# A change to a kernel

A Trainium2 kernel in raw Bass. Each change is traced through the code before it is run; then its result is given, and at the end why.

## The inputs

From the reference program:

~~~python
kernel_name = 'mk_sandwich_d1_jaxref_r4_72d827'
_drawn_inputs = setup_inputs
def setup_inputs(seed: int=0):
    np.random.seed(seed)
    _w = jnp.asarray
    def _L0_attn_setup():
        import jax, jax.numpy as jnp
        import numpy as np
        D_MODEL = 256
        NUM_HEADS = 16
        D_H = D_MODEL // NUM_HEADS
        BATCH, SEQ = (4, 512)
        key = jax.random.key(seed)
        kx, kq, kk, kv, ko = jax.random.split(key, 5)
        sigma = (2.0 / (D_MODEL + D_MODEL)) ** 0.5
        def trunc(k):
            return jax.random.truncated_normal(k, -3.0, 3.0, (D_MODEL, D_MODEL), dtype=jnp.float32) * sigma
        return {'x': jax.random.normal(kx, (BATCH, SEQ, D_MODEL), dtype=jnp.float32), 'Wq': trunc(kq), 'Wk': trunc(kk), 'Wv': trunc(kv), 'Wo': trunc(ko)}
    _L0_attn_in = _L0_attn_setup()
    def _L0_ffn_setup():
        import jax, jax.numpy as jnp
        import numpy as np
        ALPHA = 1.702
        LIMIT = 7.0
        TOP_K = 2
        key = jax.random.key(seed)
        ks = jax.random.split(key, 4)
        B, S, H, E, I = (2, 256, 256, 8, 512)
        return {'hidden_states': jax.random.normal(ks[0], (B, S, H), jnp.float32), 'router_weight': jax.random.normal(ks[1], (E, H), jnp.float32), 'router_bias': jnp.zeros((E,), jnp.float32), 'gate_up_proj': jax.random.normal(ks[2], (E, H, 2 * I), jnp.float32) * 0.02, 'gate_up_bias': jnp.zeros((E, 2 * I), jnp.float32), 'down_proj': jax.random.normal(ks[3], (E, I, H), jnp.float32) * 0.02, 'down_bias': jnp.zeros((E, H), jnp.float32)}
    _L0_ffn_in = _L0_ffn_setup()
    _d = {'L0_attn_x': _L0_attn_in['x'], 'L0_attn_Wq': _L0_attn_in['Wq'], 'L0_attn_Wk': _L0_attn_in['Wk'], 'L0_attn_Wv': _L0_attn_in['Wv'], 'L0_attn_Wo': _L0_attn_in['Wo'], 'L0_ffn_router_weight': _L0_ffn_in['router_weight'], 'L0_ffn_router_bias': _L0_ffn_in['router_bias'], 'L0_ffn_gate_up_proj': _L0_ffn_in['gate_up_proj'], 'L0_ffn_gate_up_bias': _L0_ffn_in['gate_up_bias'], 'L0_ffn_down_proj': _L0_ffn_in['down_proj'], 'L0_ffn_down_bias': _L0_ffn_in['down_bias']}
    _x0 = _d['L0_attn_x']
    _d['L0_attn_x'] = jax.random.normal(jax.random.fold_in(jax.random.key(seed), 1), (8, 1024, 256), dtype=_x0.dtype)
    del _x0
    return _d
def setup_inputs(seed=0):
    import zlib
    import numpy as np
    out = dict(_drawn_inputs(seed))
    spreads = {'L0_ffn_router_bias': (0.0, 0.486),
     'L0_ffn_gate_up_bias': (0.0, 0.1),
     'L0_ffn_down_bias': (0.0, 0.1)}
    factors = {}
    for name, (base, spread) in spreads.items():
        noise = np.random.default_rng([zlib.crc32(name.encode()), seed]).standard_normal(out[name].shape)
        drawn = base * np.exp(spread * noise) if base else spread * noise
        out[name] = jnp.asarray(drawn.astype(out[name].dtype))
    for name, factor in factors.items():
        out[name] = (out[name] * factor).astype(out[name].dtype)
    return out
~~~

## The kernel

This version passes the check below. Parts that the changes do not touch are left out, as marked.

~~~python
from contextlib import ExitStack
import concourse.bass as bass
from concourse import mybir
ALU = mybir.AluOpType
ACT = mybir.ActivationFunctionType
AX = mybir.AxisListType
F32 = mybir.dt.float32
BF16 = mybir.dt.bfloat16
I32 = mybir.dt.int32
U32 = mybir.dt.uint32
P = 128
QUAD = 32
B, S, D = 8, 1024, 256
T = B * S
H, DH = 16, 16
KT = D // P
HALF = 512
NB = HALF // P
SB = S // P
PARTS = 3
E, I = 8, 512
TOPK = 2
KI = I // P
EPS = 1e-5
# ... lines 25 to 29 left out
ROW = D + 5
REGION = T + P
TILES = T * TOPK // P + E
DUMMY = E * REGION
SPARE = 12
ENTRIES = TILES + 4
# ... lines 36 to 48 left out
def first_stage(nc, x, wq_t, wk_t, wv_t, qk_parts, v_aug, consts):
    STORES = 4 * PARTS + 1
    STEPS = 2 * B
    ident = consts["ident"]
    with ExitStack() as ctx:
        def sb(name, shape, dt=F32):
            return ctx.enter_context(nc.sbuf_tensor(name, shape, dt))
        def sem(name):
            return ctx.enter_context(nc.semaphore(name))
        w_qk = sb("w_qk", [P, KT, 2 * D])
        w_v = sb("w_v", [P, KT, D])
        xin = sb("xin", [P, 2, NB, D])
        xn = sb("xn", [P, 2, NB, D])
        stats = sb("a_stats", [P, NB, 6])
        pad = sb("a_pad", [P, 1])
        mv = sb("a_mv", [P, NB, 2])
        var = sb("a_var", [P, NB])
        rstd = sb("a_rstd", [P, NB])
# ... lines 67 to 73 left out
        weights_in = sem("weights_in")
        x_in = [sem(f"x_in{u}") for u in range(2)]
        stats_ready, mv_ready, var_ready, rstd_ready = (sem("a_" + n) for n in ("stats", "mv", "var", "rstd"))
# ... lines 77 to 79 left out
        out_done = [sem(f"a_out{u}") for u in range(2)]
# ... lines 81 to 85 left out
        def _(sp):
# ... lines 87 to 91 left out
            def store(b, u):
                sp.wait_ge(part3, b * 8 + 4 * u + 4 + 2)
                for z in range(PARTS):
                    for m in range(4):
                        sp.dma_start(qk_t[b, u, z, m // 2, m % 2], parts[:, u, z, m]).then_inc(out_done[u], 16)
                sp.wait_ge(v_ready, b * 2 + u + 2)
                sp.dma_start(v_t[b, u], vout[:, u].rearrange("p h c d -> p h (c d)")).then_inc(out_done[u], 16)
# ... lines 99 to 141 left out
        def _(act):
# ... lines 143 to 158 left out
            def values(n, u):
                act.wait_ge(v_ps, n + 1)
                act.activation(vout[:, u, :, :, 0:DH], ps_v[:].rearrange("p c (h d) -> p h c d", d=DH),
                               ACT.Copy).then_inc(v_ready, 1)
# ... lines 163 to 175 left out
        def _(pool):
            def root(n):
                pool.wait_ge(mv_ready, n + 1)
                pool.tensor_tensor(var[:], mv[:, :, 1], consts["eps"], ALU.add).then_inc(var_ready, 1)
                pool.wait_ge(var_ready, n + 1)
                pool.tensor_tensor(rstd[:], var[:], consts["power"], ALU.pow).then_inc(rstd_ready, 1)
            def third(n, u):
                for m in range(4):
                    pool.wait_ge(part2, n * 4 + m + 1)
                    pool.tensor_tensor(parts[:, u, 2, m], rest[:, m % 2], parts[:, u, 1, m],
                                       ALU.subtract).then_inc(part3, 1)
            pool.sem_inc(part3, 2)
# ... lines 188 to 196 left out
        def _(pe):
# ... lines 198 to 219 left out
            pe.wait_ge(weights_in, 48)
# ... lines 221 to 223 left out
            with pe.Fori(0, B - 1) as b:
                for u in range(2):
                    n = b * 2 + 1 + u
                    q_and_k(n, 1 - u)
                    turn_over(n + 1, u)
# ... lines 229 to 235 stand in the diff
    EXPC = [(j, q0 := max(j * P, bank * HALF), (bank + 1) * HALF - q0)
            for bank in range(2) for j in range(SB) if j * P < (bank + 1) * HALF]
    NM, NE = len(MAXC), len(EXPC)
    RS, RE, RP, RJ = 3, 3, 16, 4
    HIGH_AT = 7
# ... lines 241 to 245 left out
    with ExitStack() as ctx:
        def sb(name, shape, dt=F32):
            return ctx.enter_context(nc.sbuf_tensor(name, shape, dt))
        def sem(name):
            return ctx.enter_context(nc.semaphore(name))
# ... lines 251 to 253 left out
        cmax = sb("cmax", [P, 2, NM])
        rmax = sb("rmax", [P, 2, SB])
        mpart = sb("mpart", [P, 2, SB], BF16)
        mrow = sb("mrow", [2 * SB, P], BF16)
        pw = sb("pw", [P, RP, HALF])
# ... lines 259 to 264 stand in the diff
        loads = [sem(f"loads{s}") for s in range(SETS * 4)]
        rows_in = [sem(f"rows_in{s}") for s in range(SETS * 4)]
        ones, carried = sem("b_ones"), sem("b_carried")
        s_scores, s_cmax = sem("s_scores"), sem("s_cmax")
        s_rmax, s_mhi, s_mlo = sem("s_rmax"), sem("s_mhi"), sem("s_mlo")
# ... lines 270 to 275 stand in the diff
        first_bank = sum(q0 < HALF for j, q0, w in EXPC)
        first_out, second_out = 11, 5
        def head(i, u, d):
            far = u * 4 + d
            return far % (SETS * 4), i + far // (SETS * 4)
        block = ctx.enter_context(nc.Block())
        @block.sync
        def _(sp):
            def load(n, slot):
                at = 0
                for z, often in ((0, 3), (1, 2), (2, 1)):
                    rows = slice(at, at + often * DH)
                    sp.dma_start(qs[rows, slot], qk_parts[n, 0, z:z + 1].broadcast_to([often, DH, S])).then_inc(loads[slot], 16)
                    sp.dma_start(ks[rows, slot], qk_parts[n, 1, 0:often]).then_inc(loads[slot], 16)
                    at += often * DH
                sp.dma_start(vs[:, slot], v_aug[n]).then_inc(loads[slot], 16)
            def turn(i, u, refill=True):
# ... lines 293 to 295 left out
                sp.dma_start(o_t[quad], ot[:]).then_inc(o_out, 16)
                if refill:
                    for d in range(4):
                        load((quad + SETS) * 4 + d, u * 4 + d)
            for n in range(SETS * 4):
                load(n, n)
            with sp.Fori(0, LOOP - 1) as i:
                for u in range(SETS):
                    turn(i, u)
            for quad in range((LOOP - 1) * SETS, QUADS):
                turn(quad // SETS, quad % SETS, refill=quad + SETS < QUADS)
            sp.wait_ge(o_out, (QUADS + 1) * 16)
        @block.gpsimd
        def _(pool):
            def rows(n, slot):
                pool.wait_ge(rows_sb, n + 1)
# ... lines 312 to 317 stand in the diff
            pool.wait_ge(ones, 1)
            def low(n, par):
                pool.wait_ge(s_mhi, n + 1)
                pool.tensor_tensor(mpart[:, 1], rmax[:, par], mpart[:, 0], ALU.subtract).then_inc(s_mlo, 1)
            def cut(quad, k):
# ... lines 323 to 351 left out
        def _(dve):
            for k in range(2):
                dve.sem_inc(o_copied[k], 1)
            dve.sem_inc(o_out, 16)
            def maxima(h, par, rows=True, left=None, then=None):
                for c, (i, k0, w) in enumerate(MAXC):
# ... lines 358 to 364 left out
                    if k0 + w == (i + 1) * P:
# ... lines 366 to 368 left out
                        dve.tensor_tensor_reduce(summed[:, n % RJ, 0:w], ps_s[:, c % RS, 0:w], after[:, HALF - w:HALF], 1.0, LOWEST,
                                                 ALU.add, ALU.max, dst).then_inc(s_cmax, 1)
# ... lines 371 to 376 left out
            def second_bank_out(quad):
                dve.wait_ge(pv_done, (quad + 1) * NE + RP // 4)
                dve.tensor_copy(ot[:, HALF:S], ps_o[:, HALF:S]).then_inc(o_copied[1], 1)
            def turn(i, u, heads=4, first=False):
# ... lines 381 to 386 left out
                def first_bank_out(c=first_out):
                    if c == first_out:
                        dve.wait_ge(pv_done, quad * NE + first_bank + RP // 4)
                        dve.wait_ge(o_out, quad * 16 + 16)
                        dve.tensor_copy(ot[:, 0:HALF], ps_o[:, 0:HALF]).then_inc(o_copied[0], 1)
# ... lines 392 to 397 left out
                if 0 < heads < 4:
                    dve.wait_ge(rows_ps, HEADS)
                    slot, times = head(i, u, AHEAD + heads - 2)
                    dve.wait_ge(rows_in[slot], (times + 1) * 16)
                    dve.tensor_copy(mrow[:], rows_tile).then_inc(rows_sb, 1)
            for h in range(AHEAD):
                maxima(h, h % 2, rows=(h > 0), left=(rows_in[h - 2], 16) if h >= 2 else None)
# ... lines 405 to 407 left out
                    turn(i, u)
            for quad in range((LOOP - 1) * SETS + 1, QUADS):
                turn(quad // SETS, quad % SETS, heads=max(0, min(4, HEADS - quad * 4 - AHEAD)))
            second_bank_out(QUADS - 1)
        @block.scalar
# ... lines 413 to 418 stand in the diff
            def turn(i, u, heads=4):
                quad = i * SETS + u
                for c, (j, q0, w) in enumerate(EXPC):
                    act.wait_ge(pv_done, quad * NE + c + 1)
                    for s in range(4):
# ... lines 424 to 429 left out
                        act.activation(pw[:, g % RP, 0:w], ps_e[:, g % RE, 0:w], ACT.Exp, scale=SCALE).then_inc(e_done, 1)
            for h in range(AHEAD - 1):
                if h > 0:
                    act.wait_ge(rows_ps, h)
                high(h, h % 2)
            for turns in (range(0, E), range(E, LOOP)):
# ... lines 436 to 441 stand in the diff
                turn(quad // SETS, quad % SETS, heads=max(0, min(4, HEADS - quad * 4 - AHEAD)))
        @block.tensor
        def _(pe):
            pe.sem_inc(pv_done, RP // 4)
            def max_scores(h, slot, c, first=False):
# ... lines 447 to 453 left out
                if c == TURN_AT and not first:
                    pe.wait_ge(s_mlo, h)
                    pe.wait_ge(s_cmax, h * NM + TURN_AT + 2 - RS)
                    pe.transpose(rows_tile, mpart[:].rearrange("p z i -> p (z i)"), ident_b).then_inc(rows_ps, 1)
# ... lines 458 to 463 left out
            def weigh(quad, u, c):
# ... lines 465 to 467 left out
                if c in DIAGONAL:
                    pe.wait_ge(cut_done, quad * ND + DIAGONAL.index(c) + 1)
# ... lines 470 to 475 left out
            def turn(i, u, heads=4, more=True, first=False):
                quad = i * SETS + u
                for c in range(NE):
                    for s in range(4):
# ... lines 480 to 485 left out
                        elif d == heads and m == TURN_AT and 0 < heads < 4:
                            pe.wait_ge(s_mlo, HEADS)
                            pe.transpose(rows_tile, mpart[:].rearrange("p z i -> p (z i)"), ident_b).then_inc(rows_ps, 1)
                        if c + 1 < NE:
                            exp_scores(quad, u * 4 + s, c + 1, s)
                        elif more:
                            slot, times = head(i, u, 4 + s)
                            pe.wait_ge(rows_in[slot], (times + 1) * 16)
# ... lines 494 to 503 left out
            for s in range(4):
                pe.wait_ge(rows_in[s], 16)
# ... lines 506 to 513 left out
class Marks:
    def __init__(self, sem, start):
        self.sem, self.start, self.n = sem, start, 0
    def on(self, instruction):
        instruction.then_inc(self.sem, 1)
        self.n += 1
    def wait(self, engine):
        engine.wait_ge(self.sem, self.start + self.n)
def output_stage(nc, x, o_t, rden, wo_t, router_t, router_bias, x1, xs, consts, kept, biases_of, biases, biases_in):
    STEPS = 2 * B
    CHAIN_A, CHAIN_B = 2, 14
    FIRST = 5
    base, table, expert_f = kept
    b_gu, b_dn = biases
    iota_e = consts["iota_e"]
    with ExitStack() as ctx:
        def sb(name, shape, dt=F32):
            return ctx.enter_context(nc.sbuf_tensor(name, shape, dt))
        def sem(name):
            return ctx.enter_context(nc.semaphore(name))
# ... lines 534 to 539 left out
        on = sb("on", [P, KT, HALF])
        xin = sb("c_xin", [P, 2, NB, D])
        minus = sb("c_minus", [P, NB])
        y = sb("c_y", [P, NB, D])
        x1_sb = sb("x1_sb", [P, 2, NB, D])
        h = sb("c_h", [P, 2, NB, ROW])
        h_t = sb("h_t", [P, KT, HALF])
        stats = sb("c_stats", [P, 2, NB, 6])
        mv = sb("c_mv", [P, 2, NB, 2])
        var = sb("c_var", [P, 2, NB])
        rstd = sb("c_rstd", [P, 2, NB])
        pad = sb("c_pad", [P, 16])
# ... lines 552 to 565 left out
        zeros = sb("zeros", [P, NB, ROW])
# ... lines 567 to 580 left out
        weights_in, rd_ready = sem("c_weights_in"), sem("c_rd_ready")
# ... lines 582 to 585 left out
        on_ready, w_ps, mv_ready, var_ready, rstd_ready, x1_ready, h_ready, h_free = (sem("c_" + n) for n in (
# ... lines 587 to 598 left out
        x1_v = x1.rearrange("(b u c p) d -> b u p c d", b=B, u=2, p=P)
# ... lines 600 to 603 left out
        def _(sp):
            for k in range(2):
                sp.dma_start(den[:, k * HALF:(k + 1) * HALF], den_v[:, k * HALF:(k + 1) * HALF]).then_inc(den_in[k], 16)
            sp.dma_start(w_o[:], wo_t.rearrange("(k p) n -> p k n", p=P)).then_inc(weights_in, 16)
            sp.dma_start(w_r[:], router_t.rearrange("(k p) n -> p k n", p=P)).then_inc(weights_in, 16)
            sp.dma_start(bias_r[:], router_bias.rearrange("(a e) -> a e", a=1).broadcast_to([P, E])).then_inc(weights_in, 16)
            def load(b, u):
                for t in range(KT):
                    sp.dma_start(o_in[:, u, t], o_v[b, u, t, 0]).then_inc(loads[u], 16)
            def load_rden(b, u):
                for t in range(KT):
                    sp.dma_start(rd_in[:, u, t], rd_v[b, u, t].unsqueeze(1).broadcast_to([H // KT, DH, HALF])).then_inc(loads[u], 16)
            def load_x(b, u):
                sp.dma_start(xin[:, u], x_v[b, u]).then_inc(x_loads[u], 16)
            def store(b, u):
                sp.wait_ge(x1_ready, b * 2 + u + 1)
                sp.dma_start(x1_v[b, u], x1_sb[:, u]).then_inc(stored[u], 16)
# ... lines 621 to 623 left out
            for u in range(2):
                sp.wait_ge(rd_ready, u + 1)
                sp.dma_start(rden[:, u * HALF:(u + 1) * HALF], den[:, u * HALF:(u + 1) * HALF]).then_inc(rd_out[u], 16)
# ... lines 627 to 630 left out
            sp.dma_start(b_gu[:].rearrange("p e m -> p (e m)"), biases_of[0]).then_inc(biases_in, 16)
            sp.dma_start(b_dn[:].rearrange("p e d -> p (e d)"),
                         biases_of[1].rearrange("(a e) d -> a (e d)", a=1).broadcast_to([P, E * D])).then_inc(biases_in, 16)
# ... lines 634 to 642 left out
            for k in range(SPARE // NB):
                sp.dma_start(xs[DUMMY + k * NB * P:DUMMY + (k + 1) * NB * P, :].rearrange("(c p) d -> p c d", p=P),
                             zeros[:]).then_inc(zeros_out, 16)
            sp.wait_ge(zero_at_ready, 1)
            for u in range(2):
                sp.wait_ge(scattered[u], B * NB * TOPK * 16)
            for e in range(E):
                row = sp.value_load(zero_at[0:1, e:e + 1], min_val=0, max_val=E * REGION - P)
                sp.dma_start(xs[bass.ds(row, P), :], zeros[:, 0]).then_inc(zeros_out, 16)
            for u in range(2):
                sp.wait_ge(stored[u], (B + 1) * 16)
            sp.wait_ge(zeros_out, (E + SPARE // NB) * 16)
        @block.vector
        def _(dve):
            dve.memset(sel[:, NB], 0.0)
            for e in range(E):
                last = dve.memset(base[:, e:e + 1], float(e * REGION))
            last.then_inc(base_set, 1)
            dve.memset(zeros[:], 0.0).then_inc(zeroed, 1)
            for u in range(2):
                dve.sem_inc(stored[u], 16)
            for k in range(2):
                dve.wait_ge(den_in[k], 16)
                dve.reciprocal(den[:, k * HALF:(k + 1) * HALF], den[:, k * HALF:(k + 1) * HALF]).then_inc(rd_ready, 1)
# ... lines 667 to 673 stand in the diff
                dve.wait_ge(loads[u], (b + 1) * 4 * 16)
                dve.tensor_tensor(on[:], o_in[:, u], rd_in[:, u], ALU.mult).then_inc(on_ready, 1)
            def moments(mark, src, k):
                for c in range(NB):
                    last = dve.bn_stats(stats[:, k, c], src(c))
                mark.on(last)
                mark.wait(dve)
                dve.memset(pad[:, k:k + 1], 0.0)
                for c in range(NB):
                    last = dve.bn_aggr(mv[:, k, c], stats[:, k, c])
                last.then_inc(mv_ready, 1)
            def choose(n, mark):
                dve.wait_ge(r_ps, n + 1)
                mark.on(dve.tensor_tensor(logits[:], ps_rv, bias_r[:].unsqueeze(1).broadcast_to([P, NB, E]), ALU.add))
                mark.wait(dve)
# ... lines 689 to 692 left out
                mark.wait(dve)
                dve.tensor_tensor(diff[:], top[:], top[:, :, 0:1].broadcast_to([P, NB, E]), ALU.subtract).then_inc(ex_in, 1)
# ... lines 695 to 697 left out
                mark.wait(dve)
                mark.on(dve.tensor_copy(at_f[:], top_at[:, :, 0:TOPK]))
                mark.wait(dve)
                for k in range(TOPK):
                    last = dve.tensor_tensor(hot[:, :, k], iota_e.unsqueeze(1).broadcast_to([P, NB, E]),
                                             at_f[:, :, k:k + 1].broadcast_to([P, NB, E]), ALU.is_equal)
                mark.on(last)
                mark.wait(dve)
                dve.tensor_tensor(sel[:, 0:NB], hot[:, :, 0], hot[:, :, 1], ALU.add).then_inc(sel_ready, 1)
            def place(n, u, mark):
                dve.wait_ge(ex_ready, n + 1)
                mark.on(dve.reduce_sum(total[:], ex[:], AX.X))
                mark.wait(dve)
                mark.on(dve.reciprocal(rtotal[:], total[:]))
                mark.wait(dve)
# ... lines 713 to 719 stand in the diff
                mark.on(dve.tensor_tensor(base, base, ps_k[:, NB * E:(NB + 1) * E], ALU.add))
                for k in range(TOPK):
                    last = dve.tensor_tensor(prod[:, :, k], hot[:, :, k], pos[:], ALU.mult)
                mark.on(last)
                mark.wait(dve)
                mark.on(dve.reduce_sum(slot_f[:].rearrange("p c k -> p (c k)"), prod[:].rearrange("p c k e -> p (c k) e"), AX.X))
                mark.wait(dve)
                dve.tensor_copy(slot_i[:, u], slot_f[:].rearrange("p c k -> p (c k)")).then_inc(slots_ready, 1)
            def turn(n, u, ahead=None, before=True):
                a, r = Marks(chain_a, n * CHAIN_A), Marks(chain_b, (n - 1) * CHAIN_B)
                dve.wait_ge(w_ps, n + 1)
                moments(a, lambda c: ps_w[:, u, c], 0)
                dve.wait_ge(mv_ready, n * 2 + 1)
                dve.tensor_scalar(minus[:], mv[:, 0, :, 0], -1.0, None, ALU.mult).then_inc(minus_ready, 1)
# ... lines 734 to 736 left out
                dve.wait_ge(rstd_ready, n * 2 + 1)
# ... lines 738 to 749 left out
                dve.wait_ge(rstd_ready, n * 2 + 2)
# ... lines 751 to 763 left out
            dve.wait_ge(chain_b, STEPS * CHAIN_B)
# ... lines 765 to 767 left out
            mark.wait(dve)
            mark.on(dve.tensor_tensor(above[:], count[:].unsqueeze(2).broadcast_to([P, E, T // P]),
                                      consts["tile_at"][:, 0:T // P].unsqueeze(1).broadcast_to([P, E, T // P]), ALU.is_gt))
            mark.wait(dve)
            mark.on(dve.reduce_sum(n_tiles[:], above[:], AX.X))
            mark.wait(dve)
# ... lines 774 to 776 left out
            mark.wait(dve)
            mark.on(dve.reduce_sum(ends[:], upto[:], AX.X))
            mark.wait(dve)
            mark.on(dve.tensor_tensor(past[:], ends[:].unsqueeze(1).broadcast_to([P, ENTRIES, E]),
                                      consts["tile"].unsqueeze(2).broadcast_to([P, ENTRIES, E]), ALU.is_le))
            mark.wait(dve)
            mark.on(dve.tensor_tensor(moved[:], past[:], step[:].unsqueeze(1).broadcast_to([P, ENTRIES, E]), ALU.mult))
            mark.on(dve.reduce_sum(entry[:, 1], past[:], AX.X))
            mark.wait(dve)
# ... lines 786 to 812 left out
        def _(pool):
            def root(n, k):
# ... lines 815 to 817 left out
                pool.tensor_tensor(rstd[:, k], var[:, k], consts["power"], ALU.pow).then_inc(rstd_ready, 1)
            def scatter(n, u, half):
                if half == 0:
                    pool.wait_ge(slots_ready, n + 1)
                    pool.tensor_tensor(pad[:, 4 + u:5 + u], consts["row"], consts["row"], ALU.add)
                for k in (range(FIRST), range(FIRST, NB * TOPK))[half]:
                    pool.indirect_dma_start(out=xs, out_offset=bass.IndirectOffsetOnAxis(slot_i[:, u, k:k + 1], 0),
                                            in_=h[:, u, k // TOPK], in_offset=None).then_inc(scattered[u], 16)
            def turn(n, u, done=None, before=True):
# ... lines 827 to 830 left out
                if done is not None:
                    pool.wait_ge(scattered[u], done * NB * TOPK * 16)
                pool.sem_inc(h_free, 1)
# ... lines 834 to 843 left out
            for u in range(2):
                pool.wait_ge(scattered[u], B * NB * TOPK * 16)
        @block.tensor
        def _(pe):
            pe.wait_ge(weights_in, 48)
# ... lines 849 to 878 left out
            project(0, 0)
            turn(0, 0, before=False)
            with pe.Fori(0, B - 1) as b:
                turn(b * 2 + 1, 1)
# ... lines 883 to 889 stand in the diff
        def sb(name, shape, dt=F32):
            return ctx.enter_context(nc.sbuf_tensor(name, shape, dt))
        def sem(name):
            return ctx.enter_context(nc.semaphore(name))
        xin = sb("d_xin", [P, 2, ROW])
        w_gu = sb("w_gu", [P, 2, KT, 2 * I])
        is_it = sb("is_it", [P, 2, TOPK])
        part_of = sb("part_of", [P, 2, TOPK])
        weight = sb("weight", [P, TILES + 3])
        place = sb("place", [P, TILES + 3], I32)
        place_now = sb("place_now", [P, 2], I32)
        pad = sb("d_pad", [P, 1])
# ... lines 902 to 904 left out
        up = sb("up", [P, KI, P])
        mid = sb("mid", [P, KI, P])
        act_h = sb("act_h", [P, 2, KI, P])
        biased = sb("biased", [P, 2, D])
# ... lines 909 to 914 left out
        xt_ps, xt_ready, gu_ps, gate_ready, sig_ready, up_ready, mid_ready, act_ready, y_ps, y_biased, y_ready = (
            sem("d_" + n) for n in ("xt_ps", "xt_ready", "gu_ps", "gate_ready", "sig_ready", "up_ready", "mid_ready",
                                    "act_ready", "y_ps", "y_biased", "y_ready"))
        y_out, one_more = sem("d_y_out"), sem("d_one_more")
        is_ready, part_ready, taken, y_free, place_ready, carried = (sem("d_" + n) for n in (
# ... lines 920 to 922 left out
        def _(sp):
            def slots(j):
                return sp.value_load(table[0:1, 0, bass.ds(j, 1)], min_val=0, max_val=DUMMY + (SPARE - 1) * P)
            def load(j, u):
                sp.dma_start(xin[:, u], xs[bass.ds(slots(j), P), :]).then_inc(x_in[u], 16)
            def load_weights(n, u):
                e = sp.value_load(table[0:1, 1, bass.ds(n, 1)], min_val=0, max_val=E - 1)
                sp.dma_start(w_gu[:, u:u + 1], gate_up[bass.ds(e, 1)].rearrange("e (k p) n -> p e k n", p=P)).then_inc(w_in[u], 16)
# ... lines 931 to 935 left out
            with sp.Fori(0, TILES // 2) as i:
                j = i * 2
                for u in range(2):
                    sp.wait_ge(xt_ps, j + u + 2)
                    load(j + u + 3, 1 - u)
                    sp.wait_ge(gu_ps, 2 * (j + u) + 2)
                    load_weights(j + u + 2, u)
            for u in range(2):
                sp.wait_ge(x_in[u], (TILES // 2 + 2 - u) * 16)
                sp.wait_ge(w_in[u], (TILES // 2 + 1) * 16)
        @block.vector
        def _(dve):
            def expert_of(n):
                return dve.value_load(table[0:1, 1, bass.ds(n, 1)], min_val=0, max_val=E - 1)
            def destine(n, i, u):
                dve.wait_ge(x_in[u], i * 16 + 16)
# ... lines 952 to 958 stand in the diff
                e = expert_of(n)
                dve.wait_ge(gu_ps, 2 * n + 1)
                for m in range(KI):
                    last = dve.tensor_scalar(gate[:, u, m], ps_g[:, u, 0, m], b_gu[:, bass.ds(e, 1), m], LIMIT, ALU.add, ALU.min)
# ... lines 963 to 965 left out
                for m in range(KI):
                    last = dve.tensor_scalar(up[:, m], ps_g[:, u, 1, m], b_gu[:, bass.ds(e, 1), KI + m], LIMIT + 1, ALU.add, ALU.min)
# ... lines 968 to 970 left out
                dve.scalar_tensor_tensor(mid[:], up[:], 1 - LIMIT, gate[:, u], ALU.max, ALU.mult).then_inc(mid_ready, 1)
                dve.wait_ge(mid_ready, n + 1)
                dve.wait_ge(sig_ready, n + 1)
                dve.tensor_tensor(act_h[:, u], mid[:], sig[:, u], ALU.mult).then_inc(act_ready, 1)
            def bias_rows(n, u):
                e = expert_of(n)
                dve.wait_ge(y_ps, n + 1)
                dve.wait_ge(y_ready, n + 1)
                dve.tensor_tensor(biased[:, u], ps_y[:, u, 0:D], b_dn[:, bass.ds(e, 1)], ALU.add).then_inc(y_biased, 1)
            dve.wait_ge(biases_in, 2 * 16)
            dve.tensor_scalar(b_gu[:, :, KI:2 * KI], b_gu[:, :, KI:2 * KI], 1.0, None, ALU.add).then_inc(one_more, 1)
# ... lines 982 to 990 left out
        def _(act):
            act.preload_act_table(ACT.Sigmoid)
            def rows(n, u):
                act.wait_ge(xt_ps, n + 1)
                act.activation(x_t[:, u], ps_x[:], ACT.Copy).then_inc(xt_ready, 1)
            def sigmoid(n, u):
                act.wait_ge(gate_ready, n + 1)
                act.activation(sig[:, u], gate[:, u], ACT.Sigmoid, scale=ALPHA).then_inc(sig_ready, 1)
            act.sem_inc(y_ready, 2)
# ... lines 1000 to 1015 stand in the diff
                pool.wait_ge(y_ready, n + 3)
                pool.tensor_tensor(place_now[:, u:u + 1], place[:, bass.ds(n, 1)], consts["zero"].bitcast(I32), ALU.add).then_inc(place_ready, 1)
# ... lines 1018 to 1027 stand in the diff
            with pool.Fori(1, TILES // 2) as i:
                for u in range(2):
                    n = i * 2 + u
                    pool.wait_ge(y_out, n * 16)
                    pool.sem_inc(y_free, 1)
                    send(n, u)
            pool.wait_ge(y_out, TILES * 16)
        @block.tensor
        def _(pe):
            def expert_of(n):
                return pe.value_load(table[0:1, 1, bass.ds(n, 1)], min_val=0, max_val=E - 1)
# ... lines 1039 to 1053 left out
            pe.wait_ge(taken, 2)
# ... lines 1055 to 1058 left out
            pe.wait_ge(taken, 4)
            turn_rows(1)
            def turn(n, i, u, first=False):
                gate_or_up(n + 1, i + u, 1 - u, 0, first)
                pe.wait_ge(x_in[u], i * 16 + 32)
                pe.wait_ge(taken, 2 * (n + 3))
# ... lines 1065 to 1068 left out
                for m in range(KI):
                    last = pe.matmul(ps_y[:, u, 0:D], act_h[:, u, m], w_dn[:, bass.ds(e, 1), m], start=(m == 0), stop=(m == KI - 1))
                last.then_inc(y_ps, 1)
            pe.wait_ge(weights_in, E * 16)
            for u in range(2):
                turn(u, 0, u, first=(u == 0))
# ... lines 1075 to 1172 stand in the diff
        return nc.dram_tensor(name, shape, dt, kind="Internal").ap()
    qk_parts = scratch("qk_parts", [B * H, 2, PARTS, DH, S], BF16)
    v_aug = scratch("v_aug", [B * H, P, SB, 2 * DH])
    o_t = scratch("o_t", [B * H // 4, P, S])
# ... lines 1177 to 1183 stand in the diff
        c32 = sb("c32", list(const32.shape))
        c16 = sb("c16", list(const16.shape), BF16)
        expert_f = sb("expert_f", [P, ENTRIES])
# ... lines 1187 to 1194 stand in the diff
        consts, at = {}, 0
        for name, width in COLUMNS:
            consts[name] = c32[:, at:at + width]
            at += width
# ... lines 1199 to 1211 stand in the diff
    import numpy as np
    index = np.arange(P)
    wide = {
# ... lines 1215 to 1221 stand in the diff
                                              if wide[n].ndim > 1 else wide[n].astype(np.float32)[None, :], (P, w))
                              for n, w in COLUMNS], axis=1)
    after = index[None, :] > index[:, None]
    const16 = np.concatenate([np.eye(P), np.ones((P, P)), after, np.zeros((P, HALF - P)), np.where(after, MASKED, 0)], axis=1)
    return np.ascontiguousarray(const32), const16.astype(np.float32)
def kernel(L0_attn_x, L0_attn_Wq, L0_attn_Wk, L0_attn_Wv, L0_attn_Wo, L0_ffn_router_weight, L0_ffn_router_bias,
           L0_ffn_gate_up_proj, L0_ffn_gate_up_bias, L0_ffn_down_proj, L0_ffn_down_bias):
    import numpy as np
# ... lines 1230 to 1232 left out
    arrays = {
        "x": L0_attn_x, "wq_t": np.asarray(L0_attn_Wq).T, "wk_t": np.asarray(L0_attn_Wk).T,
# ... lines 1235 to 1249 left out
~~~

## The check

Each version is built for the chip and then run in the instruction-level simulator with its race detector on. The run must end, and the outputs must be finite and agree with the reference within bounds. A version can fail by a data race, a semaphore race, a deadlock, NaN or inf, wrong values, a read of memory that it has not written, or a refusal by the build. The simulator fills memory that was never written with NaN and refuses most reads of bytes that still belong to an earlier tile.

## Change 1, to the kernel above

~~~diff
--- before.py
+++ after.py
@@ -229,7 +229,7 @@
                     v(n, 1 - u)
             q_and_k(STEPS - 1, 1)
             v(STEPS - 1, 1)
-def attention_stage(nc, qk_parts, v_aug, o_t, ident_b, after, load_expert):
+def attention_stage(nc, qk_parts, v_aug, o_t, ident_b, after, load_expert, acc, acc_zero):
     HEADS, QUADS = B * H, B * H // 4
     SETS, AHEAD = 3, 6
     MAXC = [(i, k0, min(HALF, (i + 1) * P - k0)) for i in range(SB) for k0 in range(0, (i + 1) * P, HALF)]
@@ -259,6 +259,7 @@
         ot = sb("ot", [P, S])
         pad = sb("b_pad", [P, 2])
         summed = sb("summed", [P, RJ, HALF], BF16)
+        blank = sb("blank", [P, 1, T * D // P // E])
         ps_s = ctx.enter_context(nc.psum_tensor("ps_s", [P, RS, HALF], F32))
         ps_e = ctx.enter_context(nc.psum_tensor("ps_e", [P, RE, HALF], F32))
         ps_o = ctx.enter_context(nc.psum_tensor("ps_o", [P, S], F32))
@@ -270,6 +271,8 @@
         rows_ps, rows_sb = sem("rows_ps"), sem("rows_sb")
         e_scores, e_done = sem("e_scores"), sem("e_done")
         pv_done, cut_done = sem("pv_done"), sem("cut_done")
+        blank_set = sem("blank_set")
+        acc_v = acc[1:].rearrange("(p g n) d -> p g (n d)", p=P, g=E)
         o_copied = [sem(f"o_copied{k}") for k in range(2)]
         o_out = sem("o_out")
         rows_tile = ps_s[0:2 * SB, RS - 1, 0:P // 2].bitcast(BF16)
@@ -312,6 +315,7 @@
                 pool.wait_ge(carried, n + 1)
                 pool.tensor_tensor(pad[:, 1:2], pad[:, 0:1], pad[:, 0:1], ALU.add).then_inc(carried, 1)
                 pool.dma_start(qs[ROWS:ROWS_M, slot], mrow[:]).then_inc(rows_in[slot], 16)
+            pool.memset(blank[:], 0.0).then_inc(blank_set, 1)
             pool.memset(pad[:, 0:1], 0.0).then_inc(carried, 1)
             pool.wait_ge(carried, 1)
             pool.memset(ks[ROWS:ROWS_M], -1.0).then_inc(ones, 1)
@@ -413,6 +417,8 @@
         def _(act):
             act.preload_act_table(ACT.Exp)
             act.sem_inc(e_done, RE)
+            act.wait_ge(blank_set, 1)
+            act.dma_start(acc[0:1], blank[0:1, 0, 0:D]).then_inc(acc_zero, 16)
             def high(h, par):
                 act.wait_ge(s_rmax, h + 1)
                 act.activation(mpart[:, 0], rmax[:, par], ACT.Copy).then_inc(s_mhi, 1)
@@ -436,6 +442,7 @@
                 with act.Fori(turns.start, turns.stop) as i:
                     if turns.start == 0:
                         load_expert(act, i)
+                        act.dma_start(acc_v[:, bass.ds(i, 1)], blank[:]).then_inc(acc_zero, 16)
                     for u in range(SETS):
                         turn(i, u)
             for quad in range(LOOP * SETS, QUADS):
@@ -667,7 +674,7 @@
             dve.wait_ge(weights_in, 48)
             dve.wait_ge(base_set, 1)
             for u in range(2):
-                last = dve.tensor_scalar(h[:, u, :, D + 4], consts["place"], float((u - 2) * TOPK * HALF), None, ALU.add)
+                last = dve.tensor_scalar(h[:, u, :, D + 4], consts["place"], float((u - 2) * HALF), None, ALU.add)
             last.then_inc(places_set, 1)
             dve.wait_ge(places_set, 1)
             def normalise(n, b, u):
@@ -713,7 +720,7 @@
                 mark.on(dve.tensor_tensor(h[:, u, :, D:D + 2], ex[:, :, 0:TOPK],
                                           rtotal[:].unsqueeze(2).broadcast_to([P, NB, TOPK]), ALU.mult))
                 mark.on(dve.tensor_copy(h[:, u, :, D + 2:D + 4], at_f[:]))
-                mark.on(dve.tensor_scalar(h[:, u, :, D + 4], h[:, u, :, D + 4], float(2 * TOPK * HALF), None, ALU.add))
+                mark.on(dve.tensor_scalar(h[:, u, :, D + 4], h[:, u, :, D + 4], float(2 * HALF), None, ALU.add))
                 dve.wait_ge(k_ps, n + 1)
                 mark.on(dve.tensor_tensor(pos[:], ps_kv, base.unsqueeze(1).broadcast_to([P, NB, E]), ALU.add))
                 mark.wait(dve)
@@ -883,7 +890,7 @@
                 turn(b * 2 + 2, 0)
             turn(STEPS - 1, 1, ahead=False)
             rank(STEPS - 1)
-def expert_stage(nc, xs, ys, gate_up, w_dn, biases, loaded, consts, table, expert_f):
+def expert_stage(nc, xs, acc, acc_zero, gate_up, w_dn, biases, loaded, consts, table, expert_f, load_x1):
     b_gu, b_dn = biases
     weights_in, biases_in = loaded
     with ExitStack() as ctx:
@@ -952,7 +959,7 @@
                 dve.tensor_scalar(is_it[:, u], xin[:, u, D + 2:D + 4], expert_f[:, bass.ds(n, 1)], None, ALU.is_equal).then_inc(is_ready, 1)
                 dve.wait_ge(is_ready, n + 1)
                 dve.tensor_tensor(part_of[:, u], is_it[:, u], xin[:, u, D:D + 2], ALU.mult).then_inc(part_ready, 1)
-                dve.tensor_tensor(place[:, bass.ds(n, 1)], xin[:, u, D + 4:D + 5], is_it[:, u, 1:2], ALU.add).then_inc(taken, 1)
+                dve.tensor_tensor(place[:, bass.ds(n, 1)], xin[:, u, D + 4:D + 5], consts["zero"], ALU.add).then_inc(taken, 1)
                 dve.wait_ge(part_ready, n + 1)
                 dve.reduce_sum(weight[:, bass.ds(n, 1)], part_of[:, u], AX.X).then_inc(taken, 1)
             def hidden(n, i, u):
@@ -1000,16 +1007,18 @@
             rows(0, 0)
             rows(1, 1)
             sigmoid(0, 0)
-            with act.Fori(0, TILES // 2) as i:
-                j = i * 2
-                for u in range(2):
-                    n = j + u
-                    rows(n + 2, u)
-                    sigmoid(n + 1, 1 - u)
-                    act.wait_ge(y_biased, n + 1)
-                    act.wait_ge(taken, 2 * (n + 1))
-                    act.wait_ge(y_free, n + 1)
-                    act.activation(y[:, u], biased[:, u], ACT.Copy, scale=weight[:, bass.ds(n, 1)]).then_inc(y_ready, 1)
+            for pairs in (range(0, T // P), range(T // P, TILES // 2)):
+                with act.Fori(pairs.start, pairs.stop) as i:
+                    if pairs.start == 0:
+                        load_x1(act, i)
+                    for u in range(2):
+                        n = i * 2 + u
+                        rows(n + 2, u)
+                        sigmoid(n + 1, 1 - u)
+                        act.wait_ge(y_biased, n + 1)
+                        act.wait_ge(taken, 2 * (n + 1))
+                        act.wait_ge(y_free, n + 1)
+                        act.activation(y[:, u], biased[:, u], ACT.Copy, scale=weight[:, bass.ds(n, 1)]).then_inc(y_ready, 1)
         @block.gpsimd
         def _(pool):
             def send(n, u):
@@ -1018,10 +1027,11 @@
                 pool.wait_ge(place_ready, n + 1)
                 pool.wait_ge(carried, n + 1)
                 pool.tensor_tensor(pad[:], consts["zero"], consts["zero"], ALU.add).then_inc(carried, 1)
-                pool.indirect_dma_start(out=ys, out_offset=bass.IndirectOffsetOnAxis(place_now[:, u:u + 1], 0),
-                                        in_=y[:, u], in_offset=None).then_inc(y_out, 16)
+                pool.indirect_dma_start(out=acc, out_offset=bass.IndirectOffsetOnAxis(place_now[:, u:u + 1], 0),
+                                        in_=y[:, u], in_offset=None, compute_op=ALU.add).then_inc(y_out, 16)
             pool.sem_inc(y_free, 2)
             pool.sem_inc(carried, 1)
+            pool.wait_ge(acc_zero, (E + 1) * 16)
             send(0, 0)
             pool.wait_ge(y_out, 16)
             send(1, 1)
@@ -1075,98 +1085,84 @@
             with pe.Fori(1, TILES // 2) as i:
                 for u in range(2):
                     turn(i * 2 + u, i, u)
-def combine_stage(nc, ys, x1, out):
+def combine_stage(nc, acc, x1, x1_in, out):
+    STEPS = 2 * B
+    RA, RO = 6, 3
     with ExitStack() as ctx:
         def sb(name, shape, dt=F32):
             return ctx.enter_context(nc.sbuf_tensor(name, shape, dt))
         def sem(name):
             return ctx.enter_context(nc.semaphore(name))
-        CHAIN = 2
-        rows = sb("rows", [P, 2, NB, TOPK, D])
-        x1_in = sb("x1_in", [P, 2, NB, D])
-        both = sb("both", [P, NB, D])
+        moe = sb("moe", [P, RA, NB, D])
         normed = sb("normed", [P, 2, NB, D])
-        res = sb("res", [P, 2, NB, D])
-        stats = sb("e_stats", [P, NB, 6])
-        mv = sb("e_mv", [P, NB, 2])
-        std = sb("e_std", [P, NB])
-        rstd = sb("e_rstd", [P, NB])
+        res = sb("res", [P, RO, NB, D])
+        stats = sb("e_stats", [P, 2, NB, 6])
+        mv = sb("e_mv", [P, 2, NB, 2])
+        std = sb("e_std", [P, 2, NB])
+        rstd = sb("e_rstd", [P, 2, NB])
         pad = sb("e_pad", [P, 1])
-        rows_in = [sem(f"e_rows_in{u}") for u in range(2)]
-        x1_loaded = [sem(f"x1_loaded{u}") for u in range(2)]
-        chain, both_ready, mv_ready, std_ready, normed_ready, added = (sem("e_" + n) for n in (
-            "chain", "both_ready", "mv_ready", "std_ready", "normed_ready", "added"))
-        out_done = [sem(f"e_out{u}") for u in range(2)]
-        ys_v = ys[TOPK:].rearrange("(b u c p k) d -> b u p c (k d)", b=B, u=2, p=P, k=TOPK)
-        x1_v = x1.rearrange("(b u c p) d -> b u p c d", b=B, u=2, p=P)
-        out_v = out.rearrange("b (u c p) d -> b u p c d", u=2, p=P)
+        moe_in = [sem(f"e_moe_in{u}") for u in range(RA)]
+        out_done = [sem(f"e_out{u}") for u in range(RO)]
+        stats_ready, mv_ready, std_ready, rstd_ready, normed_ready, added = (sem("e_" + n) for n in (
+            "stats_ready", "mv_ready", "std_ready", "rstd_ready", "normed_ready", "added"))
+        acc_v = acc[1:].rearrange("(p s c) d -> s p c d", p=P, s=STEPS)
+        out_v = out.rearrange("b t d -> (b t) d").rearrange("(p s c) d -> s p c d", p=P, s=STEPS)
         block = ctx.enter_context(nc.Block())
         @block.sync
         def _(sp):
-            def load_rows(b, u):
-                sp.dma_start(rows[:, u].rearrange("p c k d -> p c (k d)"), ys_v[b, u]).then_inc(rows_in[u], 16)
-            def load_x1(b, u):
-                sp.dma_start(x1_in[:, u], x1_v[b, u]).then_inc(x1_loaded[u], 16)
-            def store(b, u):
-                sp.wait_ge(added, b * 2 + u + 3)
-                sp.dma_start(out_v[b, u], res[:, u]).then_inc(out_done[u], 16)
-            for u in range(2):
-                load_rows(0, u)
-                load_x1(0, u)
-            with sp.Fori(0, B - 1) as b:
-                for u in range(2):
-                    sp.wait_ge(both_ready, b * 2 + u + 1)
-                    load_rows(b + 1, u)
-                    store(b, u)
-                    load_x1(b + 1, u)
-            for u in range(2):
-                store(B - 1, u)
-            for u in range(2):
-                sp.wait_ge(out_done[u], (B + 1) * 16)
+            def load(n):
+                sp.dma_start(moe[:, n % RA], acc_v[n]).then_inc(moe_in[n % RA], 16)
+            for n in range(RA):
+                load(n)
+            for n in range(STEPS):
+                if n + RA < STEPS:
+                    sp.wait_ge(normed_ready, n + 1)
+                    load(n + RA)
+                sp.wait_ge(added, n + 1)
+                sp.dma_start(out_v[n], res[:, n % RO]).then_inc(out_done[n % RO], 16)
+            for u in range(RO):
+                sp.wait_ge(out_done[u], len(range(u, STEPS, RO)) * 16)
         @block.gpsimd
         def _(pool):
-            pool.sem_inc(added, 2)
-            for u in range(2):
-                pool.sem_inc(out_done[u], 16)
-            with pool.Fori(0, B) as b:
-                for u in range(2):
-                    pool.wait_ge(normed_ready, b * 2 + u + 2)
-                    pool.wait_ge(x1_loaded[u], (b + 1) * 16)
-                    pool.wait_ge(out_done[u], (b + 1) * 16)
-                    pool.tensor_tensor(res[:, u], normed[:, u], x1_in[:, u], ALU.add).then_inc(added, 1)
+            pool.wait_ge(x1_in, T // P * 16)
+            for n in range(STEPS):
+                pool.wait_ge(normed_ready, n + 1)
+                if n >= RO:
+                    pool.wait_ge(out_done[n % RO], n // RO * 16)
+                pool.tensor_tensor(res[:, n % RO], normed[:, n % 2], x1[:, n * NB:(n + 1) * NB], ALU.add).then_inc(added, 1)
         @block.scalar
         def _(act):
             act.preload_act_table(ACT.Sqrt)
-            with act.Fori(0, 2 * B) as n:
+            for n in range(STEPS):
                 act.wait_ge(mv_ready, n + 1)
-                act.activation(std[:], mv[:, :, 1], ACT.Sqrt, bias=EPS).then_inc(std_ready, 1)
+                act.activation(std[:, n % 2], mv[:, n % 2, :, 1], ACT.Sqrt, bias=EPS).then_inc(std_ready, 1)
         @block.vector
         def _(dve):
-            dve.sem_inc(normed_ready, 1)
-            with dve.Fori(0, B) as b:
-                for u in range(2):
-                    n = b * 2 + u
-                    mark = Marks(chain, n * CHAIN)
-                    dve.wait_ge(rows_in[u], (b + 1) * 16)
-                    dve.wait_ge(normed_ready, n + 1)
-                    dve.tensor_tensor(both[:], rows[:, u, :, 0], rows[:, u, :, 1], ALU.add).then_inc(both_ready, 1)
-                    dve.wait_ge(both_ready, n + 1)
-                    for c in range(NB):
-                        last = dve.bn_stats(stats[:, c], both[:, c])
-                    mark.on(last)
-                    mark.wait(dve)
-                    dve.memset(pad[:], 0.0)
-                    for c in range(NB):
-                        last = dve.bn_aggr(mv[:, c], stats[:, c])
-                    last.then_inc(mv_ready, 1)
-                    dve.wait_ge(std_ready, n + 1)
-                    mark.on(dve.reciprocal(rstd[:], std[:]))
-                    mark.wait(dve)
-                    dve.wait_ge(added, n + 1)
-                    for c in range(NB):
-                        last = dve.tensor_scalar(normed[:, u, c], both[:, c], mv[:, c, 0:1], rstd[:, c:c + 1], ALU.subtract, ALU.mult)
-                    last.then_inc(normed_ready, 1)
-                    assert mark.n == CHAIN, mark.n
+            def moments(n):
+                dve.wait_ge(moe_in[n % RA], (n // RA + 1) * 16)
+                for c in range(NB):
+                    last = dve.bn_stats(stats[:, n % 2, c], moe[:, n % RA, c])
+                last.then_inc(stats_ready, 1)
+                dve.wait_ge(stats_ready, n + 1)
+                dve.memset(pad[:], 0.0)
+                for c in range(NB):
+                    last = dve.bn_aggr(mv[:, n % 2, c], stats[:, n % 2, c])
+                last.then_inc(mv_ready, 1)
+            def normalise(n):
+                dve.wait_ge(std_ready, n + 1)
+                dve.reciprocal(rstd[:, n % 2], std[:, n % 2]).then_inc(rstd_ready, 1)
+                dve.wait_ge(rstd_ready, n + 1)
+                if n >= 2:
+                    dve.wait_ge(added, n - 1)
+                for c in range(NB):
+                    last = dve.tensor_scalar(normed[:, n % 2, c], moe[:, n % RA, c], mv[:, n % 2, c, 0:1],
+                                             rstd[:, n % 2, c:c + 1], ALU.subtract, ALU.mult)
+                last.then_inc(normed_ready, 1)
+            moments(0)
+            for n in range(1, STEPS):
+                moments(n)
+                normalise(n - 1)
+            normalise(STEPS - 1)
 def ffn_attention_kernel(nc, x, wq_t, wk_t, wv_t, wo_t, router_t, router_bias, gate_up, gate_up_bias, down, down_bias,
                          const32, const16, out):
     def scratch(name, shape, dt=F32):
@@ -1177,7 +1173,7 @@
     rden = scratch("rden", [B * H, S])
     x1 = scratch("x1", [T, D])
     xs = scratch("xs", [DUMMY + SPARE * P, ROW])
-    ys = scratch("ys", [TOPK * (T + 1), D])
+    acc = scratch("acc", [T + 1, D])
     with ExitStack() as ctx:
         def sb(name, shape, dt=F32):
             return ctx.enter_context(nc.sbuf_tensor(name, shape, dt))
@@ -1187,8 +1183,8 @@
         base = sb("base", [P, E])
         table = sb("table", [P, 2, ENTRIES], I32)
         w_dn = sb("w_dn", [P, E, KI, D])
-        consts_in, weights_in, biases_in = (ctx.enter_context(nc.semaphore(n)) for n in (
-            "consts_in", "expert_weights_in", "expert_biases_in"))
+        consts_in, weights_in, biases_in, acc_zero, x1_in = (ctx.enter_context(nc.semaphore(n)) for n in (
+            "consts_in", "expert_weights_in", "expert_biases_in", "acc_zero", "x1_in"))
         def load_expert(engine, e):
             engine.dma_start(w_dn[:, bass.ds(e, 1)], down[bass.ds(e, 1)].rearrange("e (k p) n -> p e k n", p=P)).then_inc(weights_in, 16)
         opening_stage(nc, const32, const16, c32, c16, consts_in)
@@ -1199,13 +1195,17 @@
         for n, name in enumerate(("ident_b", "ones_b", "before_b")):
             consts[name] = c16[:, n * P:(n + 1) * P]
         first_stage(nc, x, wq_t, wk_t, wv_t, qk_parts, v_aug, consts)
-        attention_stage(nc, qk_parts, v_aug, o_t, consts["ident_b"], c16[:, 3 * P:3 * P + HALF], load_expert)
+        attention_stage(nc, qk_parts, v_aug, o_t, consts["ident_b"], c16[:, 3 * P:3 * P + HALF], load_expert, acc, acc_zero)
         b_gu = sb("b_gu", [P, E, 2 * KI])
         b_dn = sb("b_dn", [P, E, D])
         output_stage(nc, x, o_t, rden, wo_t, router_t, router_bias, x1, xs, consts, (base[:], table, expert_f),
                      (gate_up_bias, down_bias), (b_gu, b_dn), biases_in)
-        expert_stage(nc, xs, ys, gate_up, w_dn, (b_gu, b_dn), (weights_in, biases_in), consts, table, expert_f)
-        combine_stage(nc, ys, x1, out)
+        x1_sb = sb("x1_all", [P, T // P, D])
+        x1_v = x1.rearrange("(p n) d -> p n d", p=P)
+        def load_x1(engine, n):
+            engine.dma_start(x1_sb[:, bass.ds(n, 1)], x1_v[:, bass.ds(n, 1)]).then_inc(x1_in, 16)
+        expert_stage(nc, xs, acc, acc_zero, gate_up, w_dn, (b_gu, b_dn), (weights_in, biases_in), consts, table, expert_f, load_x1)
+        combine_stage(nc, acc, x1_sb, x1_in, out)
 COLUMNS = (("ident", P), ("iota_e", E), ("row", 1), ("region", E), ("tile_at", ENTRIES), ("tile", ENTRIES),
            ("not_after", E * E), ("eps", NB), ("power", NB), ("place", NB), ("zero", 1))
 def constants():
@@ -1215,7 +1215,7 @@
         "ident": np.eye(P), "iota_e": np.arange(E), "row": index.reshape(P, 1), "region": np.arange(E) * REGION,
         "tile_at": np.arange(ENTRIES) * P, "tile": np.arange(ENTRIES),
         "not_after": (np.arange(E)[None, :] <= np.arange(E)[:, None]).reshape(-1),
-        "place": TOPK * (index[:, None] + P * np.arange(NB)[None, :] + 1), "zero": np.zeros(1),
+        "place": index[:, None] + P * np.arange(NB)[None, :] + 1, "zero": np.zeros(1),
         "eps": np.full(NB, EPS), "power": np.full(NB, -0.5),
     }
     const32 = np.concatenate([np.broadcast_to(wide[n].astype(np.float32).reshape(-1 if wide[n].ndim == 1 else P, w)
~~~

### Trace

1. Hunks in order.
- `attention_stage` takes `acc`, `acc_zero`. It gains `blank` [P,1,2048] F32 (T*D/P/E = 8192*256/128/8), semaphore `blank_set`, and view `acc_v`.
- Pool sets `blank`. Activation stores it to `acc[0:1]` once and to `acc_v[:, i]` for i = 0..7.
- Output stage: the place column steps by HALF rather than TOPK*HALF.
- Expert stage: place loses the expert-rank addend, activation's loop is split at 64 with `load_x1`, and the scatter becomes an accumulate into `acc` after a wait on `acc_zero`.
- `combine_stage` is rewritten: six `moe` slots, three `res` slots, unrolled.
- Kernel: `acc` replaces `ys`, `acc_zero` and `x1_in` are outer semaphores, and `x1_all` is [P,64,256].
- The constant `place` loses its factor TOPK.

2. Are the zeroed rows exactly those used? `"(p g n) d -> p g (n d)"` over 8192 rows gives n = 8, so 2048 floats per partition and group. That matches `blank`. Eight groups plus row 0 cover 8193 rows. The increments are 9*16 = 144 and the wait is `(E + 1) * 16` = 144, a full count, so it means that every zero has landed. Activation waits for `blank_set` 1 before its first read; pool's memset has no wait before it. That part closes.

3. Place numbers. At n = 0, u = 0 the column starts as place - 1024, then gains 1024: p + 128c + 1. At u = 1 it starts at place - 512 and gives place + 512. At n = 15 (u = 1), the eighth addition gives place + 7680, so the last token gets 127+384+1+7680 = 8192, the last row of `acc`. No row is out of bounds.

4. Can one scatter name a row twice? A tile belongs to one expert and a token's two experts differ, so real rows are unique. Padding rows all name row 0. The Trainium skill's DMA page says repeated indices in an accumulate lose additions. Here a padding row has weight 0 because `xin[:, u, D:D + 2]` is 0, even where expert 0 makes `is_it` 1. Thus each lost addend is 0, and `acc[1:]` never reads row 0.

5. Do two accumulates overlap between tiles? `send(0, 0)`, then `pool.wait_ge(y_out, 16)`, `send(1, 1)`; in the loop n = 2 waits for 32, n = 3 for 48, n = 135 for 2160. Each waits for the full count of its predecessors, and the stage ends with `TILES * 16`. The issuing engine is gpsimd, which accumulation needs.

6. `x1_all` loads run for i = 0..63, one column each: 64*16 = 1024, the value pool awaits in combine. DRAM `x1` was stored before: `sp.wait_ge(stored[u], (B + 1) * 16)`. The view token = p*64 + n equals combine's p*64 + s*4 + c, and `out_v` uses the same split. The activation pairs cover 0..63 and 64..67, 68 trips as before.

7. Combine slots. `moe` reload of n+6 waits for `normed_ready` n+1, the last reader of slot n%6. `normed`: normalise(2) waits for `added` 1, normalise(15) for 14, each the reader of the slot's former tile. `res`: pool n = 3 waits for `out_done[0]` 16, n = 15 for 80. `mv` and `std`: moments(n) follows normalise(n-2) on the vector queue, which waited for `std_ready` n-1. Statistics reach bn_aggr through `stats_ready` n+1 and the scalars through `rstd_ready` and `std_ready`. The final waits are 6, 5, 5 stores. No deadlock: moments(n) asks nothing of normalise(n-1), and moments(6) needs only normed_ready 1, given before it.

8. Space. Expert stage: common buffers 38,280 B, biases 8,448, `x1_all` 65,536, then about 42 KiB, near 155 KB of roughly 208 KiB. No refusal.

9. How long does `blank` stay in use? It lives in attention_stage's ExitStack. Nine DMAs read it, the last issued at i = 7. Who waits for them there? `acc_zero` is new in this diff, so the unchanged hidden lines cannot wait for it. The diff adds one wait only, `pool.wait_ge(acc_zero, (E + 1) * 16)`, in the expert stage. Issue is not completion.

10. Are those bytes written before that wait? With allocation in code order, attention has 38,280 common, qs and ks 24,576 each, vs 12,288, small ones 448, pw 32,768, ot 4,096, pad 8, summed 4,096. `blank` starts near 141,136 and ends near 149,328. The shapes of qs, ks and vs are inferred from the views, since their lines are left out.
Output stage begins at 46,728 and its seen buffers take about 64 KB. The left-out ones look like index-sized tables, so it may stop short of 141 KB.
Expert stage: x1_all ends at 112,264, xin at 114,352, w_gu at 130,736, small ones near 131,892. With x_t 2,048, gate and sig 4,096 each (lines left out), `up` lies near 142,132 to 144,180, `mid` to 146,228, and `act_h` to 150,324. All three lie on old `blank` bytes.

11. Is the first write of `up` ordered behind the DMA reads? `hidden` on vector waits for `gu_ps`, `x_in` counts, `sig_ready` and its own marks. Tensor gets there from `x_in`, `w_in` and row copies. Pool passes the `acc_zero` wait without an increment that vector needs for tile 0: `y_free` and `carried` are raised before that wait. A barrier at the block's end orders engines, but the printed code gives no evidence that it waits for DMAs; zeros, stores and even unused prefetches each get an explicit closing wait. Those waits could also serve semaphore reuse, so this is strong but not conclusive. In time the reads end long before, yet no semaphore says so.

12. Weighing. Values, counts, bounds and the combine ring close. The remaining fault is a DMA read of `blank` unordered with a later write of reused SBUF. It rests on the allocator's reuse and on block ends not awaiting DMAs. Forecast: a data race between the zeroing stores' source and a later stage's buffer, with a sizeable chance of a pass if either assumption fails.

Verdict before the run: it fails with a data race (chance of passing: 45 in 100).

### Result

The version failed with a data race.

~~~text
RaceCondition: Single-core race (core 0)
WRITE(up) without proper synchronization with prior op READ(blank) that updates acc_zero to 144, but this WRITE only waited on acc_zero >= 0. The prior op is SDMA packets on HWDGE queue of Activation (qActDynamicHW) engines 0,1,2,3,4,5,6,7,8,9,10,11,12,13,14,15 (#16 on engine 0).
Prior Instruction I-7633 : ACT DMACopy out=[dt.float32@acc_set:R[Activation_tmp_7631][[16384, 128], [1, 2048]], R64[Activation_bcreg1_lo:Activation_bcreg1_hi]] in=[dt.float32@blank_set:[[2048, 128], [1, 2048]], R64[Activation_bcreg1_lo:Activation_bcreg1_hi]] queue=qActDynamicHW mode=Copy oob_is_err=True cce_op=AluOpType.bypass single_packet=False ant_dge_precooked=True  update:S[acc_zero]+=16
Current Instruction I-13703 : DVE TensorScalarPtr out=[dt.float32@up_set:[[512, 128], [1, 128]]] in=[dt.float32@ps_g_set+512:[[2048, 128], [1, 128]], dt.float32@b_gu_set:R[DVE_tmp_13708][[64, 128], [8, 1]], 8] op0=AluOpType.add reverse0=False op1=AluOpType.min reverse1=False apply_transpose=False is_tensor_scalar_addr=False is_scalar_tensor_tensor=False is_tensor_tensor_scan=False negate_second_output=False 
~~~

## Trying a fix

Steps 9 to 11 found this fault: the message's read of `blank` is a zeroing store that brings `acc_zero` to 144, and the vector write of `up` saw only 0. Attention must await 144 before its block ends, which covers every later reuse of `blank`.

~~~diff
--- before.py
+++ after.py
@@ -309,4 +309,5 @@
                 turn(quad // SETS, quad % SETS, refill=quad + SETS < QUADS)
             sp.wait_ge(o_out, (QUADS + 1) * 16)
+            sp.wait_ge(acc_zero, (E + 1) * 16)
         @block.gpsimd
         def _(pool):
~~~

Nine stores give 9 * 16 = 144, and activation issues them without needing anything from sync's final wait, so no deadlock follows. Sync then carries their completion through the block's end, as it does for `o_out`, before `blank` is freed. The later pool wait stays satisfied. The remaining risk is a second fault behind the stop: the accumulating scatter with its repeated row 0, or the rewritten combine ring, though both close on paper. Chance of passing: 86 in 100.

The patched version stopped with an error in the simulator.

~~~text
ValueError: indirect scatter repeats destination indices within one instruction (index: positions) {0: [95, 96, 97, 98, 99, 100, 101, 102, 103, 104, 105, 106, 107, 108, 109, 110, 111, 112, 113, 114, 115, 116, 117, 118, 119, 120, 121, 122, 123, 124, 125, 126, 127]} with compute_op=add: trn2 combines the initial value with ONE of those positions' data, not all of them; destination indices must be unique within an indirect DMA
~~~

### A second try, on top of the first

The race is gone, and a second fault that it hid now shows; the first cause stands. The message finds index 0 at positions 95 to 127 of one scatter with `compute_op=add`. These are a tile's padding rows, copied from `zeros`, whose column D + 4 is 0. The change set it off by making `ys` writes accumulates into `acc`. Step 4 held that zero addends make repeats harmless, but the check demands unique indices. A repair must give each padding row its own zeroed destination. Rows 0 to 127 of `acc` can serve, with tokens starting at row P. `zeros` supplies the numbers: each store of it lays partitions 0 to 127 on consecutive rows, so any P padding rows in sequence differ modulo P. The dummy tiles come from the same buffer. Both `acc[1:]` views and the `place` constant must move with it.

~~~diff
--- before.py
+++ after.py
@@ -273,5 +273,5 @@
         pv_done, cut_done = sem("pv_done"), sem("cut_done")
         blank_set = sem("blank_set")
-        acc_v = acc[1:].rearrange("(p g n) d -> p g (n d)", p=P, g=E)
+        acc_v = acc[P:].rearrange("(p g n) d -> p g (n d)", p=P, g=E)
         o_copied = [sem(f"o_copied{k}") for k in range(2)]
         o_out = sem("o_out")
@@ -420,5 +420,5 @@
             act.sem_inc(e_done, RE)
             act.wait_ge(blank_set, 1)
-            act.dma_start(acc[0:1], blank[0:1, 0, 0:D]).then_inc(acc_zero, 16)
+            act.dma_start(acc[0:P], blank[:, 0, 0:D]).then_inc(acc_zero, 16)
             def high(h, par):
                 act.wait_ge(s_rmax, h + 1)
@@ -667,5 +667,8 @@
                 last = dve.memset(base[:, e:e + 1], float(e * REGION))
             last.then_inc(base_set, 1)
-            dve.memset(zeros[:], 0.0).then_inc(zeroed, 1)
+            dve.memset(zeros[:, :, 0:D + 4], 0.0)
+            for c in range(NB):
+                last = dve.tensor_copy(zeros[:, c, D + 4:D + 5], consts["row"])
+            last.then_inc(zeroed, 1)
             for u in range(2):
                 dve.sem_inc(stored[u], 16)
@@ -1107,5 +1110,5 @@
         stats_ready, mv_ready, std_ready, rstd_ready, normed_ready, added = (sem("e_" + n) for n in (
             "stats_ready", "mv_ready", "std_ready", "rstd_ready", "normed_ready", "added"))
-        acc_v = acc[1:].rearrange("(p s c) d -> s p c d", p=P, s=STEPS)
+        acc_v = acc[P:].rearrange("(p s c) d -> s p c d", p=P, s=STEPS)
         out_v = out.rearrange("b t d -> (b t) d").rearrange("(p s c) d -> s p c d", p=P, s=STEPS)
         block = ctx.enter_context(nc.Block())
@@ -1175,5 +1178,5 @@
     x1 = scratch("x1", [T, D])
     xs = scratch("xs", [DUMMY + SPARE * P, ROW])
-    acc = scratch("acc", [T + 1, D])
+    acc = scratch("acc", [T + P, D])
     with ExitStack() as ctx:
         def sb(name, shape, dt=F32):
@@ -1217,5 +1220,5 @@
         "tile_at": np.arange(ENTRIES) * P, "tile": np.arange(ENTRIES),
         "not_after": (np.arange(E)[None, :] <= np.arange(E)[:, None]).reshape(-1),
-        "place": index[:, None] + P * np.arange(NB)[None, :] + 1, "zero": np.zeros(1),
+        "place": index[:, None] + P * np.arange(NB)[None, :] + P, "zero": np.zeros(1),
         "eps": np.full(NB, EPS), "power": np.full(NB, -0.5),
     }
~~~

Padding now names distinct rows 0 to 127, and tokens name 128 to 8319, the last row of T + P. The zeroing stores still number nine, so 144 stands. Weight columns of padding remain 0, and the memset and copies write disjoint bytes, with `zeroed` raised by the last copy. The risks are a left-out use of `zeros` that needs its last column to be 0, and a fault in the combine ring, not yet reached. Chance of passing: 85 in 100.

The patched version passed the check.

The runs confirm both causes. The first patch orders the reads of `blank` before the reuse of its bytes; the second makes the indices unique, which the check demands, and changes no output value. The patched version was not run on a chip. The first forecast's "both close on paper" was false for the scatter. Attention's end now awaits the nine stores, and `acc` grows by 127 rows. The copies into `zeros` passed only together with the shifted views, so they are not proven alone.

## Why change 1 failed

The deciding rule is the DMA page's in the Trainium skill: a DMA's data movement is known finished only at the full semaphore count. The end of attention's block did not supply that for activation's stores of `blank`. Before the change `blank` and its stores did not exist, and the closing waits that are printed, such as those on `o_out`, `stored`, `zeros_out` and `y_out`, await their stores before the blocks end.

The second rule is the same page's: destination indices must be unique within one indirect DMA. Of repeated ones a plain scatter keeps one writer's data, and an accumulate adds only one addend. Before the change the scatter into `ys` was a plain write, and its padding rows fell below row TOPK, which `ys[TOPK:]` never read. As an accumulate, it is refused by the check whatever the addends are; here they were zeros for a row that is not read, so the values would not have suffered.

On a chip the order is equally missing, and a late read would store expert data as zeros. The whole output stage lies between, so actual harm is unlikely and not run.

The trace in hindsight. Steps 9 to 11 decided the first run. Its result settles both doubts of step 12: the bytes are reused, and the block's end did not await activation's DMAs.

Step 10's "seen buffers take about 64 KB" for the output stage is partly inferred: the printed declarations sum to 41,600 bytes, and the figure is reached only with `o_in`, `rd_in`, `den` and `w_o`, which are seen in use but whose declarations are left out. Its "All three lie on old `blank` bytes" is loose: by its own addresses `act_h` ends at 150,324, past the end of `blank` at 149,328, so it overlaps only in part. Its addresses recount, but rest on left-out shapes of `qs`, `ks`, `vs`, `x_t`, `gate` and `sig`.

Step 4 saw the repeated row 0 and rightly found it harmless in value, but did not ask whether the check admits it. The race stopped the first run before any scatter into `acc`, so this second fault showed only once the race was mended. Step 12 therefore named too little as "the remaining fault". The combine ring of step 7 held in the patched version.

To carry over. When a change adds a DMA that reads a stage-scoped SBUF buffer, check that its full completion count is awaited before any engine or DMA writes the buffer's bytes again; a wait before the stage's block ends does this for every later use. A wait placed in a later stage on one engine does not order the other engines' writes to the reused bytes, unless they come behind an increment that this engine makes after the wait, or behind a block's end. When a plain scatter becomes an accumulate, check that its indices are unique within each DMA, padding rows included; this check refuses repeats even where their addends are zero.
